# A change to a kernel

A Trainium2 kernel in raw Bass for eight cores. Each change is traced through the code before it is run; then its result is given, and at the end why.

## The inputs

From the reference program:

~~~python
kernel_name = 'mk_sandwich_d1_jaxref_1024_862c37'
def setup_inputs(seed: int = 0):
    np.random.seed(seed)
    _w = jnp.asarray
    def _L0_attn_setup():
        import jax, jax.numpy as jnp
        import numpy as np
        B, T = (4, 4096)
        D_MODEL, N_HEADS = (1024, 16)
        N_SINKS, WINDOW = (4, 512)
        D_HEAD = D_MODEL // N_HEADS
        key = jax.random.key(seed)
        k1, k2, k3, k4, k5 = jax.random.split(key, 5)
        s = D_MODEL ** (-0.5)
        x = jax.random.normal(k1, (B, T, D_MODEL), dtype=jnp.float32)
        Wq = jax.random.normal(k2, (D_MODEL, D_MODEL), dtype=jnp.float32) * s
        Wk = jax.random.normal(k3, (D_MODEL, D_MODEL), dtype=jnp.float32) * s
        Wv = jax.random.normal(k4, (D_MODEL, D_MODEL), dtype=jnp.float32) * s
        Wo = jax.random.normal(k5, (D_MODEL, D_MODEL), dtype=jnp.float32) * s
        return {'x': x, 'Wq': Wq, 'Wk': Wk, 'Wv': Wv, 'Wo': Wo}
    _L0_attn_in = _L0_attn_setup()
    def _L0_ffn_setup():
        import jax, jax.numpy as jnp
        import numpy as np
        def _bitlinear(x, w_latent):
            scale = jax.lax.stop_gradient(jnp.clip(jnp.mean(jnp.abs(w_latent), axis=1, keepdims=True), 1e-05, None))
            tern = jnp.clip(jnp.round(w_latent / scale), -1.0, 1.0)
            w = w_latent + jax.lax.stop_gradient(tern - w_latent)
            return x @ (w * scale).T
        key = jax.random.key(seed)
        ks = jax.random.split(key, 6)
        dim, hidden, rank = (1024, 4096, 16)
        B, S = (4, 4096)
        x = jax.random.normal(ks[0], (B, S, dim), dtype=jnp.float32)
        w_fc = 0.02 * jax.random.normal(ks[1], (hidden, dim), dtype=jnp.float32)
        w_proj = 0.02 * jax.random.normal(ks[2], (dim, hidden), dtype=jnp.float32)
        u = 0.02 * jax.random.normal(ks[3], (hidden, rank), dtype=jnp.float32)
        v = 0.02 * jax.random.normal(ks[4], (rank, dim), dtype=jnp.float32)
        fast_b = jax.random.normal(ks[5], (rank, rank), dtype=jnp.float32)
        gate = jnp.float32(0.05)
        return {'x': x, 'fast_b': fast_b, 'w_fc': w_fc, 'w_proj': w_proj, 'u': u, 'v': v, 'gate': gate}
    _L0_ffn_in = _L0_ffn_setup()
    _d = {
        "L0_attn_x": _L0_attn_in["x"],
        "L0_attn_Wq": _L0_attn_in["Wq"],
        "L0_attn_Wk": _L0_attn_in["Wk"],
        "L0_attn_Wv": _L0_attn_in["Wv"],
        "L0_attn_Wo": _L0_attn_in["Wo"],
        "L0_ffn_fast_b": _L0_ffn_in["fast_b"],
        "L0_ffn_w_fc": _L0_ffn_in["w_fc"],
        "L0_ffn_w_proj": _L0_ffn_in["w_proj"],
        "L0_ffn_u": _L0_ffn_in["u"],
        "L0_ffn_v": _L0_ffn_in["v"],
        "L0_ffn_gate": _L0_ffn_in["gate"],
    }
    _x0 = _d["L0_attn_x"]
    _d["L0_attn_x"] = jax.random.normal(jax.random.fold_in(jax.random.key(seed), 1), (2, 16384, 1024), dtype=_x0.dtype)
    del _x0
    return _d
~~~

## The kernel

This version passes the check below. Parts that the changes do not touch are left out, as marked.

~~~python
import numpy as np
from contextlib import ExitStack
import concourse.bass as bass
import concourse.mybir as mybir
from concourse.bass_utils import run_bass_kernel_spmd
F32 = mybir.dt.float32
BF16 = mybir.dt.bfloat16
FP8 = mybir.dt.float8e4
AF = mybir.ActivationFunctionType
ALU = mybir.AluOpType
AX = mybir.AxisListType
B, T, D = 2, 16384, 1024
HF, R = 4096, 16
NH, DH, SINKS, WIN, CTX = 16, 64, 4, 512, 516
CPB = 4
ACT_TOT = 516
ACT0 = T - ACT_TOT
NACT = ACT_TOT // CPB
NIN = ACT0 // CPB
TOK = NIN + NACT
EPS = 1e-5
NEG = -1.0e9
TT = 512
NTILE = TOK // TT
NSUB = TT // 128
NI = TOK // 128
ROWB = TOK - 256
DCN = D // 128
HCN = HF // 128
OCN = D // 128
NFU = HF // 128
NPU = OCN * 4
NUNIT = NFU + NPU
GRP = 4
NSLOT = 9
AHEAD = 7
NG = 6
GROWS = [128, 128, 128, 128, 128, 5]
CA, CB, CS, CN = 512, 640, 641, 645
T_QUAD = NG + 1
QSTEPS = 17
T_LAST = T_QUAD + 4 * QSTEPS
T_WO = T_LAST + 3
T_NORM = T_WO + 4
STEP_S = {3: 0, 8: 1, 11: 2, 14: 3}
STEP_T = {4: 0, 9: 1, 12: 2, 15: 3}
STEP_O = {7: 0, 10: 1, 13: 2, 16: 3}
def fc_step(j, hc):
    return 4 + 16 * (j - 1) + hc // 4
def proj_step(j, s, half):
    return s if j == 0 else 4 + 16 * (j - 1) + 8 + 2 * s + half
def build_nc():
    nc = bass.Bass("TRN2", target_bir_lowering=False)
    DI = lambda n, s: nc.dram_tensor(n, s, F32, kind="ExternalInput")
    t_x = DI("x", [TOK, D])
    t_ctx = DI("ctx", [CN, D])
    t_mw = DI("mw", [128, WIN])
    t_ms = DI("ms", [NH, SINKS])
    t_cvec = DI("cvec", [128, 8])
    t_id = DI("ident", [128, 128])
# ... lines 61 to 70 left out
    t_xa = nc.dram_tensor("xa", [NACT, D], F32, kind="Internal")
    t_out = nc.dram_tensor("out", [TOK, D], F32, kind="ExternalOutput")
    with ExitStack() as octx:
        sbuf = lambda n, s, dt: octx.enter_context(nc.sbuf_tensor(n, s, dt))
        s_fc = sbuf("Sfc", [128, DCN * HF], BF16)
        s_pj = sbuf("Spj", [128, HCN * D], FP8)
        hsc2 = sbuf("hsc2", [128, NFU], F32)
        oscb = sbuf("oscb", [128, D], F32)
        cvec = sbuf("cvecs", [128, 8], F32)
        identb = sbuf("identb", [128, 128], BF16)
# ... lines 81 to 99 left out
        with ExitStack() as pctx:
            psb = lambda n, s, dt: pctx.enter_context(nc.sbuf_tensor(n, s, dt))
# ... lines 102 to 112 left out
        with ExitStack() as actx:
            asb = lambda n, s, dt: actx.enter_context(nc.sbuf_tensor(n, s, dt))
            ctxT = asb("ctxT", [128, DCN * CN + 2], BF16)
            wsl = [asb(f"wsl{i}", [128, DCN * 256], BF16) for i in range(2)]
            QA = asb("QA", [128, 256], BF16)
            QB = asb("QB", [128, DCN * NH], BF16)
            KS = asb("KS", [128, DCN * SINKS], BF16)
            VS = asb("VS", [SINKS, D], BF16)
            mask = asb("mask", [128, WIN], BF16)
            msB = asb("msB", [NH, SINKS], F32)
            OT = asb("OT", [128, DCN * NACT + 2], BF16)
            ast6 = asb("ast6", [128, 12], F32)
            amv = asb("amv", [128, 16], F32)
            alv = asb("alv", [128, 8], F32)
            ars = asb("ars", [128, 8], F32)
            nmx = asb("nmx", [128, 4], F32)
            sB = asb("sB", [NH, 2 * SINKS], F32)
            pB = asb("pB", [NH, SINKS], BF16)
            pBT = asb("pBT", [SINKS, NH], BF16)
            with ExitStack() as lctx:
                lsb = lambda n, s, dt: lctx.enter_context(
                    nc.sbuf_tensor(n, s, dt))
                lrow = lsb("lrow", [128, D], F32)
                lnb = lsb("lnb", [128, D], BF16)
            with ExitStack() as kctx:
                ksb = lambda n, s, dt: kctx.enter_context(
                    nc.sbuf_tensor(n, s, dt))
                KT = ksb("KT", [128, 2 * WIN], BF16)
                Vt = ksb("Vt", [128, 4 * 256], BF16)
                Pb = ksb("Pb", [128, CTX], BF16)
                PT = ksb("PT", [128, 640], BF16)
            with ExitStack() as yctx:
                yB = yctx.enter_context(nc.sbuf_tensor("yB", [1, D], F32))
        fcb = [octx.enter_context(nc.psum_tensor(f"fcb{i}", [128, 512], F32))
               for i in range(3)]
        pjp = octx.enter_context(nc.psum_tensor("pjp", [128, 1024], F32))
        xp = octx.enter_context(nc.psum_tensor("xp", [128, 1024], F32))
        pt = octx.enter_context(nc.psum_tensor("pt", [128, 1024], BF16))
        pjb = [pjp[:, 0:512], pjp[:, 512:1024]]
        xh = [xp[:, 0:512], xp[:, 512:1024]]
        held = [xh[0], xh[1], fcb[0][:], fcb[1][:]]
        tbank = [b.bitcast(BF16) for b in pjb]
        xb = [b.bitcast(BF16) for b in xh]
        v3 = lambda t, w: t[:].rearrange("p (c t) -> p c t", t=w)
        sfc3 = v3(s_fc, HF)
# ... lines 158 to 170 left out
        def spj_cols(n):
            q, k = divmod(n - NFU, 4)
            return s_pj[:].rearrange("p (c o) -> p c o", o=D)[
                :, 8 * k:8 * k + 8, q * 128:q * 128 + 128]
        sem = lambda n: octx.enter_context(nc.semaphore(n))
# ... lines 176 to 179 left out
        d_idf = sem("d_idf")
        d_x0 = [sem("d_x00"), sem("d_x01")]
        d_stg = [sem(f"d_stg{i}") for i in range(NSLOT)]
        d_tr = [sem(f"d_tr{i}") for i in range(3)]
        d_xs = [sem("d_xs0"), sem("d_xs1")]
        d_xt = [sem("d_xt0"), sem("d_xt1")]
        d_xr = [sem("d_xr0"), sem("d_xr1")]
        d_out = [sem("d_out0"), sem("d_out1")]
        d_row = sem("d_row")
        d_msk = sem("d_msk")
        d_wt = [sem("d_wt0"), sem("d_wt1")]
        d_act = sem("d_act")
        d_xaw = sem("d_xaw")
        a_fbg = sem("a_fbg")
        p_g = sem("p_g")
        a_g = sem("a_g")
        a_abs = sem("a_abs")
        v_thr = sem("v_thr")
        v_us = sem("v_us")
        p_ut = sem("p_ut")
        a_ut = sem("a_ut")
        v_ab = sem("v_ab")
        p_lr = sem("p_lr")
        v_lr = sem("v_lr")
        p_un = sem("p_un")
# ... lines 205 to 211 left out
        v_lnr = sem("v_lnr")
        p_lt = sem("p_lt")
        a_lt = sem("a_lt")
        p_k = sem("p_k")
        a_k = sem("a_k")
        p_q = sem("p_q")
        a_q = sem("a_q")
        p_v = sem("p_v")
        a_v = sem("a_v")
        p_s = sem("p_s")
        v_mx = sem("v_mx")
        a_e = sem("a_e")
        v_pn = sem("v_pn")
        p_t = sem("p_t")
        a_t = sem("a_t")
        p_o = sem("p_o")
        a_o = sem("a_o")
        p_bt = sem("p_bt")
        a_bt = sem("a_bt")
        p_bo = sem("p_bo")
        a_bo = sem("a_bo")
        p_wo = sem("p_wo")
        a_wo = sem("a_wo")
        v_att = sem("v_att")
        p_fc = sem("p_fc")
        a_rl = sem("a_rl")
        v_r2 = sem("v_r2")
# ... lines 239 to 250 left out
        v_own = sem("v_own")
        a_own = sem("a_own")
        block = octx.enter_context(nc.Block())
        @block.sync
        def _(sync):
            def wload(n):
                m = n - NSLOT
                if m >= 0:
                    sync.wait_ge(v_ab, m + 1)
                    if m < NFU:
                        sync.dma_start_transpose(
                            sfc3[:, :, m * 128:m * 128 + 128], tern[m % 3][:]
                        ).then_inc(d_tr[m % 3], 16)
                if n < NFU:
                    src = t_wfc[n * 128:(n + 1) * 128, :]
                else:
                    q, k = divmod(n - NFU, 4)
                    src = t_wpj[q * 128:(q + 1) * 128, k * D:(k + 1) * D]
                sync.dma_start(stg[n % NSLOT][:], src).then_inc(
                    d_stg[n % NSLOT], 16)
            def load(dst, i, landed):
                if i >= NI - 2:
                    sync.wait_ge(d_xaw, 32)
                if i == NI - 1:
                    sync.dma_start(dst[:], t_xa[0:128, :]).then_inc(landed,
                                                                    16)
                    return
                sync.dma_start(dst[:], t_x[i * 128:(i + 1) * 128, :]
                               ).then_inc(landed, 16)
                if i == NI - 2:
                    sync.wait_ge(landed, 16 * (i // 2 + (landed is not
                                                         d_xs[0])))
                    sync.dma_start(dst[0:1, :], t_xa[128:129, :]
                                   ).then_inc(landed, 16)
            def after_norm1(i):
                if i >= NI:
                    return
                sync.wait_ge(v_xn, i + 1)
                if i % NSUB == 0:
                    sync.wait_ge(p_fc, HCN * (i // NSUB))
                s = i % NSUB
                sync.dma_start_transpose(
                    xnT3[:, :, s * 128:s * 128 + 128], xn[i % 2][:]
                ).then_inc(d_xt[i % 2], 16)
                if i + 2 < NI:
                    load(xs[i % 2], i + 2, d_xs[i % 2])
            def after_norm2(i):
                sync.wait_ge(v_out, i + 1)
                sync.dma_start(t_out[i * 128:(i + 1) * 128, :], yy[i % 2][:]
                               ).then_inc(d_out[i % 2], 16)
                if i + 2 < NI:
                    load(xr[i % 2], i + 2, d_xr[i % 2])
            load(xs[0], 0, d_xs[0])
            wload(0)
            load(xs[1], 1, d_xs[1])
            wload(1)
            wload(2)
            sync.dma_start(x0[0], t_x[256:384, :]).then_inc(d_x0[0], 16)
            wload(3)
            sync.dma_start(us[:], t_u[:, :]).then_inc(d_us, 16)
            sync.dma_start(x0[1], t_x[384:512, :]).then_inc(d_x0[1], 16)
            for n in range(4, 7):
                wload(n)
            sync.dma_start(identf[:], t_id[:, :]).then_inc(d_idf, 16)
            sync.wait_ge(v_xn, 1)
            wload(7)
            sync.wait_ge(v_xn, 2)
            for n in range(8, NUNIT):
                wload(n)
            sync.wait_ge(v_ab, NUNIT - 2)
            load(xs[0], 4, d_xs[0])
            sync.wait_ge(v_ab, NUNIT - 1)
            load(xs[1], 5, d_xs[1])
            sync.wait_ge(v_ab, NUNIT)
            load(xr[0], 0, d_xr[0])
            load(xr[1], 1, d_xr[1])
            for j in range(NTILE):
                i = NSUB * j
                if j > 0:
                    after_norm2(i - 1)
                after_norm1(i + 4)
                after_norm2(i)
                after_norm1(i + 5)
                after_norm2(i + 1)
                after_norm1(i + 6)
                after_norm1(i + 7)
                after_norm2(i + 2)
            after_norm2(NI - 1)
            sync.wait_ge(d_out[0], 16 * (NI // 2))
            sync.wait_ge(d_out[1], 16 * (NI // 2))
        @block.gpsimd
        def _(gp):
            def rows(g):
                if g > 0:
                    gp.wait_ge(v_lnr, g)
                gp.dma_start(lrow[0:GROWS[g], :],
                             t_ctx[g * 128:g * 128 + GROWS[g], :]
                             ).then_inc(d_row, 16)
            def weights(m, src):
                gp.dma_start(wsl[m % 2][:], src).then_inc(d_wt[m % 2], 16)
            piece = lambda t, q: t[q * 128:(q + 1) * 128, :]
            gp.dma_start(identb[:], t_id[:, :]).then_inc(d_cst, 16)
            gp.wait_ge(p_un, NPU)
            rows(0)
# ... lines 355 to 359 left out
            weights(1, piece(t_wq, 0))
            for g in range(3, NG):
                rows(g)
            for q in range(4):
                gp.wait_ge(p_k, 2 * q + 2)
                weights(3 * q + 2, piece(t_wv, q))
                gp.wait_ge(p_q, q + 1)
                weights(3 * q + 3, piece(t_wk, q + 1) if q < 3 else
                        piece(t_wo, 0))
                gp.wait_ge(p_v, 2 * q + 2)
                weights(3 * q + 4, piece(t_wq, q + 1) if q < 3 else
                        piece(t_wo, 1))
            gp.dma_start(xA, t_ctx[CA:CA + 128, :]).then_inc(d_act, 16)
# ... lines 373 to 383 left out
        def _(te):
            def turn(i):
                te.wait_ge(v_xn, i + 1)
                if i > 0:
                    te.wait_ge(a_xt, i)
                if i == 2:
                    te.wait_ge(a_ut, 1)
                for dc in range(DCN):
                    tr = te.transpose(pt[:, dc * 128:dc * 128 + 128],
                                      xn[i % 2][:, dc * 128:dc * 128 + 128],
                                      identb[:])
                tr.then_inc(p_xt, 1)
            def fc(j, hc):
# ... lines 397 to 399 left out
                elif n > 2:
                    te.wait_ge(v_r2, n - 2 - HCN)
                if j == 0:
                    te.wait_ge(d_tr[hc % 3], 16 * (hc // 3 + 1))
# ... lines 404 to 412 left out
            def proj_part(i, half, lo, hi, dst):
                j, s = divmod(i, NSUB)
                for hc in range(lo, hi):
                    if s == 0 and half == 0 and j == 0:
                        te.wait_ge(a_r2, hc + 1)
                    elif s == 0 and half == 0:
                        te.wait_ge(v_r2, HCN * (j - 1) + hc + 1)
                    mm = te.matmul(
                        dst,
# ... lines 422 to 426 left out
            def proj(i, half):
                n = 2 * i + half
                if i < NSUB:
                    if i > 1:
                        te.wait_ge(v_y, n - 3)
                    proj_part(i, 1, 0, HCN, pjb[i % 2]).then_inc(p_pj, 2)
                    return
                te.wait_ge(v_y, n - 1)
                proj_part(i, half, 0, HCN, pjb[half]).then_inc(p_pj, 1)
            def ut(g):
                te.wait_ge(v_us, g + 1)
                te.wait_ge(a_xt, NSUB if g > 0 else 2)
                if g > 0:
                    te.wait_ge(a_ut, g)
                for k in range(GRP):
                    c = ((g % 2) * GRP + k) * R
                    tr = te.transpose(pt[0:16, k * 128:k * 128 + 128],
                                      usd[:, c:c + R], identb[:])
                tr.then_inc(p_ut, 1)
            def low_rank(n):
                g, k = divmod(n, GRP)
                c = ((g % 2) * GRP + k) * 128
                te.wait_ge(a_ut, g + 1)
                for half in range(2):
                    if n > 0:
                        te.wait_ge(v_lr, 2 * (n - 1) + half + 1)
                    te.matmul(xh[half], uTs[0:16, c:c + 128],
                              gfold[0:16, half * 512:half * 512 + 512],
                              start=True, stop=True).then_inc(p_lr, 1)
            def unit(n):
                if n > NFU + 1:
                    te.wait_ge(a_ev, n - NFU - 1)
                te.wait_ge(v_ab, n + 1)
                for blk in range(DCN):
                    cols = slice(blk * 128, blk * 128 + 128)
                    mm = te.transpose(tbank[n % 2][:, cols],
                                      tern[n % 3][:, cols], identb[:])
                mm.then_inc(p_un, 1)
            def out_scale(q):
                if q == 0:
                    te.wait_ge(d_idf, 16)
                    te.wait_ge(a_rl, HCN)
                if q == 4:
                    te.wait_ge(a_osc, 1)
                te.wait_ge(v_thr, NFU // GRP + q + 1)
                te.matmul(fcb[2][:, (q % 4) * 128:(q % 4) * 128 + 128],
                          thr[:, NFU + q:NFU + q + 1].broadcast_to((128, 128)),
                          identf[:], start=True, stop=True).then_inc(p_osc, 1)
            def wt(m):
                te.wait_ge(d_wt[m % 2], 16 * (m // 2 + 1))
                return wsl[m % 2]
            def ln_turn(g):
# ... lines 479 to 482 left out
                elif g == 1:
                    te.wait_ge(v_y, 3)
                else:
                    te.wait_ge(a_lt, g - 1)
                for dc in range(DCN):
                    tr = te.transpose(xb[g % 2][:, dc * 128:dc * 128 + n],
                                      lnb[0:n, dc * 128:dc * 128 + 128],
                                      identb[0:n, 0:n])
                tr.then_inc(p_lt, 1)
            def keys(q, k):
                w = wt(3 * q)
                if k == 0:
                    if q == 0:
                        te.wait_ge(a_lt, NG)
                    else:
                        te.wait_ge(a_t, 4 * q)
                elif q > 0:
                    te.wait_ge(a_o, 2 * q)
                for dc in range(DCN):
                    mm = te.matmul(
                        xh[k], w[:, dc * 256 + k * 128:
                                 dc * 256 + k * 128 + 128],
                        ctxT3[:, dc, 0:WIN],
                        start=(dc == 0), stop=(dc == DCN - 1))
                if k == 1:
                    te.wait_ge(a_k, 2 * q + 1)
                    for kk in range(2):
                        for dc in range(DCN):
# ... lines 511 to 520 left out
                for lo, n, at in ((CA, 128, 0), (CB, 1, 256)):
                    for kk in range(2):
                        for dc in range(DCN):
                            mm = te.matmul(
                                xh[0][:, at + kk * n:at + kk * n + n],
                                w[:, dc * 256 + kk * 128:
                                  dc * 256 + kk * 128 + 128],
                                ctxT3[:, dc, lo:lo + n],
                                start=(dc == 0), stop=(dc == DCN - 1))
                mm.then_inc(p_q, 1)
            def values(q, k):
                w = wt(3 * q + 2)
                if k == 1:
                    te.wait_ge(a_t, 4 * q + 1)
                for kk in range(2):
                    lo = (2 * k + kk) * 128
                    for dc in range(DCN):
                        mm = te.matmul(
                            xh[1 - k][:, kk * 256:kk * 256 + 256],
                            ctxT3[:, dc, lo:lo + 128],
                            w[:, dc * 256:dc * 256 + 256],
                            start=(dc == 0), stop=(dc == DCN - 1))
                if k == 1:
                    te.wait_ge(a_v, 2 * q + 1)
                    for dc in range(DCN):
                        mm = te.matmul(
                            xh[1][0:SINKS, 0:256], ctxT3[:, dc, CS:CN],
                            w[:, dc * 256:dc * 256 + 256],
                            start=(dc == 0), stop=(dc == DCN - 1))
                mm.then_inc(p_v, 1)
            def scores(h):
                q, k = divmod(h, 4)
                r = slice(64 * (h % 2), 64 * (h % 2) + 64)
                te.wait_ge(a_q, q + 1)
                if h == 0:
                    te.wait_ge(d_msk, 32)
                if k > 0:
                    te.wait_ge(a_t, h)
                if k == 1:
                    te.wait_ge(a_v, 2 * q + 2)
                if k == 2:
                    te.wait_ge(a_o, 2 * q + 1)
                qa = QA[r, (k // 2) * 128:(k // 2) * 128 + 128]
                te.matmul(xh[0], identb[:], mask[:], start=True, stop=False)
                te.matmul(xh[0], qa, KT[r, (k // 2) * WIN:
                                        (k // 2) * WIN + WIN],
                          start=False, stop=True)
                te.matmul(xh[1][:, 0:SINKS], qa,
                          KS[r, (h // 2) * 4:(h // 2) * 4 + 4],
                          start=True, stop=True).then_inc(p_s, 1)
            def turn_p(h):
                te.wait_ge(v_pn, h + 1)
                for kc in range(4):
                    te.transpose(xb[0][:, kc * 128:kc * 128 + 128],
                                 Pb[:, kc * 128:kc * 128 + 128], identb[:])
                te.transpose(xb[0][0:SINKS, 512:640], Pb[:, WIN:CTX],
                             identb[:]).then_inc(p_t, 1)
            def weighted(h):
                q, k = divmod(h, 4)
                r = slice(64 * (h % 2), 64 * (h % 2) + 64)
                te.wait_ge(a_t, h + 1)
                if k == 0:
                    te.wait_ge(a_v, 2 * q + 2)
                for kc in range(4):
                    te.matmul(xh[1][r, 128:256],
                              Vt[:, kc * 256 + k * 64:kc * 256 + k * 64 + 64],
                              PT[:, kc * 128:kc * 128 + 128],
                              start=(kc == 0), stop=False)
                te.matmul(xh[1][r, 128:256], VS[:, h * 64:h * 64 + 64],
                          PT[0:SINKS, 512:640],
                          start=False, stop=True).then_inc(p_o, 1)
            def row_scores():
                te.wait_ge(a_t, NH)
                for c in range(DCN):
                    mm = te.matmul(xh[0][0:NH, 0:SINKS],
                                   QB[:, c * NH:c * NH + NH],
                                   KS[:, c * 4:c * 4 + 4],
                                   start=(c == 0), stop=(c == DCN - 1))
                mm.then_inc(p_s, 1)
            def row_turn():
                te.wait_ge(v_pn, NH + 1)
                te.transpose(xb[0][0:SINKS, 0:NH], pB[:],
                             identb[0:NH, 0:NH]).then_inc(p_bt, 1)
            def row_weighted():
                te.wait_ge(a_bt, 1)
                te.wait_ge(a_o, 8)
                for c in range(DCN):
                    mm = te.matmul(xh[1][:, c * NH:c * NH + NH],
                                   VS[:, c * 128:c * 128 + 128], pBT[:],
                                   start=True, stop=True)
                mm.then_inc(p_bo, 1)
# ... lines 612 to 627 left out
            def attend(t):
                if 1 <= t <= NG:
                    ln_turn(t - 1)
                elif T_QUAD <= t < T_LAST:
                    q, s = divmod(t - T_QUAD, QSTEPS)
                    if s < 2:
                        keys(q, s)
                    elif s == 2:
                        queries(q)
                    elif s in (5, 6):
                        values(q, s - 5)
                    elif s in STEP_S:
                        scores(4 * q + STEP_S[s])
                    elif s in STEP_T:
                        turn_p(4 * q + STEP_T[s])
                    else:
                        weighted(4 * q + STEP_O[s])
                elif t == T_LAST:
                    row_scores()
                elif t == T_LAST + 1:
                    row_turn()
                elif t == T_LAST + 2:
                    row_weighted()
                elif T_WO <= t < T_WO + 4:
                    outputs(t - T_WO)
            te.wait_ge(d_cst, 16)
            te.wait_ge(a_fbg, 1)
            te.wait_ge(d_w, 48)
# ... lines 656 to 667 left out
            low_rank(1)
            te.wait_ge(a_xt, NSUB)
            for n in range(NUNIT):
                if n >= NFU:
                    unit(n)
                if n % GRP == 1 and n + 3 < NFU:
                    ut(n // GRP + 1)
                if 2 <= n < HCN + 2:
                    fc(0, n - 2)
                if n == 0:
# ... lines 678 to 707 left out
        def _(sc):
            own = [0]
            def settled(inst):
                own[0] += 1
                inst.then_inc(a_own, 1)
                sc.wait_ge(a_own, own[0])
            def rstd(dst, tmp, var):
                n = var.shape[0]
                settled(sc.activation(tmp, var, AF.Ln, bias=eps_p[0:n, :]))
                return sc.activation(dst, tmp, AF.Exp, scale=-0.5)
            def rstd1(i):
                sc.wait_ge(v_x1, i + 1)
                rstd(rs1[:, i:i + 1], lv1[:, i:i + 1],
                     mv1[:, 2 * i + 1:2 * i + 2]).then_inc(a_x1, 1)
            def rstd2(i):
                sc.wait_ge(v_y2, i + 1)
                rstd(rs2[:, i:i + 1], lv2[:, i:i + 1],
                     mv2[:, 2 * i + 1:2 * i + 2]).then_inc(a_y2, 1)
            def turned(i):
                s = i % NSUB
                sc.wait_ge(p_xt, i + 1)
                sc.activation(xnT3[:, :, s * 128:s * 128 + 128],
                              pt[:].rearrange("p (c t) -> p c t", t=128),
                              AF.Copy).then_inc(a_xt, 1)
            def relu(j, hc):
                n = HCN * j + hc
                if 1 < n < HCN + 2:
                    sc.wait_ge(a_r2, n - 1)
                elif n > 1:
                    sc.wait_ge(v_r2, n - 1 - HCN)
                sc.wait_ge(p_fc, n + 1)
                sc.activation(rpp[n % 2][:], fcb[n % 3][:, 0:TT], AF.Relu,
                              scale=(hsc2 if j > 0 else thr)[:, hc:hc + 1]
                              ).then_inc(a_rl, 1)
            def square(hc):
                sc.wait_ge(a_rl, hc + 1)
                sc.activation(r2[:, hc * TT:(hc + 1) * TT], rpp[hc % 2][:],
                              AF.Square).then_inc(a_r2, 1)
            def abssum(n):
                sc.wait_ge(d_stg[n % NSLOT], 16 * (n // NSLOT + 1))
                if n > 0:
                    sc.wait_ge(a_abs, n)
                sc.activation(absd[:], stg[n % NSLOT][:], AF.Abs,
                              accum_out=wsum[:, n:n + 1]).then_inc(a_abs, 1)
            def evac(n):
                sc.wait_ge(p_un, n - NFU + 1)
                sc.activation(spj_cols(n),
                              tbank[n % 2].rearrange("p (c t) -> p c t",
                                                     t=128),
                              AF.Copy, saturate=False).then_inc(a_ev, 1)
            def out_scale(half):
                sc.wait_ge(p_osc, 4 * half + 4)
                sc.activation(oscb[:, half * 512:half * 512 + 512],
                              fcb[2][:, 0:512], AF.Copy,
                              scale=8.0).then_inc(a_osc, 1)
            def ut_copy(g):
                if g > 1:
                    sc.wait_ge(p_lr, 2 * GRP * (g - 1))
                sc.wait_ge(p_ut, g + 1)
                sc.activation(uTs[0:16, (g % 2) * 512:(g % 2) * 512 + 512],
                              pt[0:16, 0:512], AF.Copy).then_inc(a_ut, 1)
            def norm_rstd(g, n):
                sc.wait_ge(v_lst, g + 1)
                rstd(ars[0:n, g:g + 1], alv[0:n, g:g + 1],
                     amv[0:n, 2 * g + 1:2 * g + 2]).then_inc(a_lrs, 1)
            def ln_turned(g):
                n = GROWS[g]
                sc.wait_ge(p_lt, g + 1)
                sc.activation(
                    ctxT3[:, :, g * 128:g * 128 + n],
                    xb[g % 2].rearrange("p (c t) -> p c t", t=128)[:, :, 0:n],
                    AF.Copy).then_inc(a_lt, 1)
            def keys(q, k):
                sc.wait_ge(p_k, 2 * q + k + 1)
                cp = sc.activation(KT[:, k * WIN:k * WIN + WIN], xh[k],
                                   AF.Copy)
                if k == 1:
                    cp = sc.activation(KS[:, q * 8:q * 8 + 8], xh[0][:, 0:8],
                                       AF.Copy)
                cp.then_inc(a_k, 1)
            def queries(q):
                sc.wait_ge(p_q, q + 1)
                if q == 0:
                    sc.wait_ge(v_zero, 1)
                sc.activation(QA[:], xh[0][:, 0:256], AF.Copy)
                for e in range(2):
                    r = slice(64 * e, 64 * e + 64)
                    at = 36 * q + e
                    cp = sc.activation(QB[r, at:at + 19:18],
                                       xh[0][r, 256:258], AF.Copy)
                cp.then_inc(a_q, 1)
            def values(q, k):
                sc.wait_ge(p_v, 2 * q + k + 1)
                cp = sc.activation(Vt[:, k * 512:k * 512 + 512], xh[1 - k],
                                   AF.Copy)
                if k == 1:
                    cp = sc.activation(VS[:, q * 256:q * 256 + 256],
                                       xh[1][0:SINKS, 0:256], AF.Copy)
                cp.then_inc(a_v, 1)
            def scores(h):
                sc.wait_ge(v_mx, h + 1)
                sc.activation(Pb[:], xp[:, 0:CTX], AF.Exp, scale=0.125,
                              bias=nmx[:, 1:2],
                              accum_out=nmx[:, 2:3]).then_inc(a_e, 1)
            def turn_p(h):
                sc.wait_ge(p_t, h + 1)
                sc.activation(PT[:, 0:512], xb[0][:, 0:512], AF.Copy)
                sc.activation(PT[0:SINKS, 512:640], xb[0][0:SINKS, 512:640],
                              AF.Copy).then_inc(a_t, 1)
            def weighted(h):
                if h % 2 == 1:
                    sc.wait_ge(p_o, h + 1)
                    sc.activation(OT3[:, h // 2, 0:128], xh[1][:, 128:256],
                                  AF.Copy).then_inc(a_o, 1)
            def row_scores():
                sc.wait_ge(v_mx, NH + 1)
                sc.activation(sB[:, 4:8], sB[:, 0:4], AF.Exp, scale=0.125,
                              bias=nmx[0:NH, 1:2],
                              accum_out=nmx[0:NH, 2:3]).then_inc(a_e, 1)
            def row_turn():
                sc.wait_ge(p_bt, 1)
                sc.activation(pBT[:], xb[0][0:SINKS, 0:NH],
                              AF.Copy).then_inc(a_bt, 1)
            def row_weighted():
                sc.wait_ge(p_bo, 1)
                for e in range(2):
                    r = slice(64 * e, 64 * e + 64)
                    cp = sc.activation(
                        OT3[r, :, 128:129],
                        xh[1][r, e:e + 127:18].unsqueeze(2), AF.Copy)
                cp.then_inc(a_bo, 1)
            def outputs(p):
                if p % 2 == 1:
                    cols = slice((p // 2) * 512, (p // 2) * 512 + 512)
                    sc.wait_ge(p_wo, p + 1)
                    sc.activation(yA[:, cols], xh[0], AF.Copy)
                    sc.activation(yB[:, cols], xh[1][0:1, :],
                                  AF.Copy).then_inc(a_wo, 1)
            def attend(t):
                if t <= NG:
                    if t < NG:
                        norm_rstd(t, GROWS[t])
                    if t > 0:
                        ln_turned(t - 1)
                elif t < T_LAST:
                    q, s = divmod(t - T_QUAD, QSTEPS)
                    if s < 2:
                        keys(q, s)
                    elif s == 2:
                        queries(q)
                    elif s in (5, 6):
                        values(q, s - 5)
                    elif s in STEP_S:
                        scores(4 * q + STEP_S[s])
                    elif s in STEP_T:
                        turn_p(4 * q + STEP_T[s])
                    else:
                        weighted(4 * q + STEP_O[s])
                elif t == T_LAST:
                    row_scores()
                elif t == T_LAST + 1:
                    row_turn()
                elif t == T_LAST + 2:
                    row_weighted()
                elif t < T_WO + 4:
                    outputs(t - T_WO)
                elif t == T_NORM:
                    norm_rstd(NG, 128)
                elif t == T_NORM + 1:
                    norm_rstd(NG + 1, 1)
            sc.dma_start(cvec[:], t_cvec[:, :]).then_inc(d_cv, 16)
            sc.dma_start(fbTf[:], t_fbT[:, :]).then_inc(d_w, 16)
# ... lines 880 to 885 left out
            sc.wait_ge(d_w, 48)
            sc.activation(fbTg[:], fbTf[:], AF.Copy,
                          scale=gatef[0:16, 0:1]).then_inc(a_fbg, 1)
            rstd1(1)
            abssum(1)
# ... lines 891 to 896 left out
            sc.activation(gfold[:], pjp[0:16, :], AF.Copy,
                          scale=0.5).then_inc(a_g, 1)
            ut_copy(0)
            turned(2)
# ... lines 901 to 940 left out
        def _(ve):
            own = [0]
            def settled(inst):
                own[0] += 1
                inst.then_inc(v_own, 1)
                ve.wait_ge(v_own, own[0])
            def rows1(i):
                return x0[i - 2] if i in (2, 3) else xs[i % 2][:]
            def stats1(i):
                if i in (2, 3):
                    ve.wait_ge(d_x0[i - 2], 16)
                else:
                    ve.wait_ge(d_xs[i % 2], 16 * (i // 2 + (i < 2))
                               + (16 if i == NI - 2 else 0))
                if i > 0:
                    ve.wait_ge(v_x1, i)
                ve.bn_stats(st6[:, 0:6], rows1(i)[:, 0:512])
                settled(ve.bn_stats(st6[:, 6:12], rows1(i)[:, 512:1024]))
                ve.bn_aggr(mv1[:, 2 * i:2 * i + 2], st6[:]).then_inc(v_x1, 1)
            def apply1(i):
                ve.wait_ge(a_x1, i + 1)
                if 1 < i < 6:
                    ve.wait_ge(p_xt, i - 1)
                elif i > 1:
                    ve.wait_ge(d_xt[i % 2], 16 * (i // 2 - 2))
                ve.tensor_scalar(xn[i % 2][:], rows1(i),
                                 mv1[:, 2 * i:2 * i + 1], rs1[:, i:i + 1],
                                 ALU.subtract, ALU.mult).then_inc(v_xn, 1)
            def norm1(i):
                stats1(i)
                apply1(i)
            def scaled(i, half):
# ... lines 973 to 982 left out
                ve.tensor_tensor(yy[i % 2][:, cols], src, oscb[:, cols],
                                 ALU.mult).then_inc(v_y, 1)
                ve.wait_ge(v_y, n + 1)
                if half == 0 and i > 0:
# ... lines 987 to 989 left out
            def stats2(i):
                ve.wait_ge(v_st, 2 * i + 2)
                ve.bn_aggr(mv2[:, 2 * i:2 * i + 2], s2[:]).then_inc(v_y2, 1)
            def norm2(i):
                ve.wait_ge(a_y2, i + 1)
                settled(ve.tensor_scalar(yy[i % 2][:], yy[i % 2][:],
                                         mv2[:, 2 * i:2 * i + 1],
                                         rs2[:, i:i + 1],
                                         ALU.subtract, ALU.mult))
            def plus_x(i):
                ve.wait_ge(d_xr[i % 2], 16 * (i // 2 + 1)
                           + (16 if i == NI - 2 else 0))
                ve.tensor_tensor(yy[i % 2][:], yy[i % 2][:], xr[i % 2][:],
                                 ALU.add).then_inc(v_out, 1)
            def square(j, hc):
                n = HCN * j + hc
                ve.wait_ge(a_rl, n + 1)
                ve.tensor_tensor(r2[:, hc * TT:(hc + 1) * TT],
                                 fcb[n % 3][:, 0:TT], rpp[n % 2][:],
                                 ALU.mult).then_inc(v_r2, 1)
            def group(g):
                ve.wait_ge(a_abs, GRP * g + GRP)
                c = slice(GRP * g, GRP * g + GRP)
                if g < NFU // GRP:
# ... lines 1014 to 1017 left out
                    ve.tensor_tensor(hsc2[:, c], thr[:, c], thr[:, c],
                                     ALU.mult).then_inc(v_thr, 1)
                    settled(ve.reciprocal(rthr[:, c], thr[:, c]))
                    if g > 1:
                        ve.wait_ge(p_ut, g - 1)
                    ve.tensor_tensor(
# ... lines 1024 to 1026 left out
                        rthr[:, c].unsqueeze(2).broadcast_to((128, GRP, R)),
                        ALU.mult).then_inc(v_us, 1)
                else:
                    q = NFU + g - NFU // GRP
# ... lines 1031 to 1035 left out
                    ve.tensor_scalar(nthr[:, q:q + 1], thr[:, q:q + 1], -1.0,
                                     None, ALU.mult).then_inc(v_thr, 1)
                ve.wait_ge(v_thr, g + 1)
            def cut(n):
# ... lines 1040 to 1058 left out
                else:
                    settled(ve.tensor_scalar(below[n % 2][:],
                                             stg[n % NSLOT][:],
                                             nthr[:, c:c + 1], None,
                                             ALU.is_lt))
                ve.scalar_tensor_tensor(tern[n % 3][:], stg[n % NSLOT][:],
# ... lines 1065 to 1067 left out
            def stats(g, src):
                n = src.shape[0]
                ve.bn_stats(ast6[0:n, 0:6], src[:, 0:512])
                settled(ve.bn_stats(ast6[0:n, 6:12], src[:, 512:1024]))
                ve.bn_aggr(amv[0:n, 2 * g:2 * g + 2],
                           ast6[0:n, :]).then_inc(v_lst, 1)
                ve.wait_ge(a_lrs, g + 1)
            def ln(g):
                n = GROWS[g]
                if g == 0:
                    ve.memset(QB[:], 0.0).then_inc(v_zero, 1)
                ve.wait_ge(d_row, 16 * (g + 1))
                stats(g, lrow[0:n, :])
                if g > 0:
                    ve.wait_ge(p_lt, g)
                ve.tensor_scalar(lnb[0:n, :], lrow[0:n, :],
                                 amv[0:n, 2 * g:2 * g + 1],
                                 ars[0:n, g:g + 1], ALU.subtract,
                                 ALU.mult).then_inc(v_lnr, 1)
            def scores(h):
                ve.wait_ge(p_s, h + 1)
                settled(ve.reduce_max(nmx[:, 0:1], xp[:, 0:CTX], axis=AX.X,
                                      negate=True))
                ve.tensor_scalar(nmx[:, 1:2], nmx[:, 0:1], 0.125, None,
                                 ALU.mult).then_inc(v_mx, 1)
                ve.wait_ge(a_e, h + 1)
                settled(ve.reciprocal(nmx[:, 3:4], nmx[:, 2:3]))
                ve.tensor_scalar(Pb[:], Pb[:], nmx[:, 3:4], None,
                                 ALU.mult).then_inc(v_pn, 1)
            def row_scores():
                ve.wait_ge(p_s, NH + 1)
                ve.wait_ge(d_msk, 32)
                settled(ve.tensor_tensor(sB[:, 0:4], xh[0][0:NH, 0:SINKS],
                                         msB[:], ALU.add))
                settled(ve.reduce_max(nmx[0:NH, 0:1], sB[:, 0:4], axis=AX.X,
                                      negate=True))
                ve.tensor_scalar(nmx[0:NH, 1:2], nmx[0:NH, 0:1], 0.125, None,
                                 ALU.mult).then_inc(v_mx, 1)
                ve.wait_ge(a_e, NH + 1)
                settled(ve.reciprocal(nmx[0:NH, 3:4], nmx[0:NH, 2:3]))
                ve.tensor_scalar(pB[:], sB[:, 4:8], nmx[0:NH, 3:4], None,
                                 ALU.mult).then_inc(v_pn, 1)
            def residual(k, y, x):
                n = y.shape[0]
                g = NG + k
                ve.wait_ge(a_wo, 2)
                stats(g, y)
                settled(ve.tensor_scalar(y, y, amv[0:n, 2 * g:2 * g + 1],
                                         ars[0:n, g:g + 1], ALU.subtract,
                                         ALU.mult))
                ve.wait_ge(d_act, 16 * (k + 1))
                ve.tensor_tensor(y, y, x, ALU.add).then_inc(v_att, 1)
            def attend(t):
                if t < NG:
                    ln(t)
                elif T_QUAD <= t < T_LAST:
                    q, s = divmod(t - T_QUAD, QSTEPS)
                    if s in STEP_S:
                        scores(4 * q + STEP_S[s])
                elif t == T_LAST:
                    row_scores()
                elif t == T_NORM:
                    residual(0, yA, xA)
                elif t == T_NORM + 1:
                    residual(1, yB[:], xB)
# ... lines 1133 to 1188 left out
def _stage_inputs(L0_attn_x, Wq, Wk, Wv, Wo, fast_b, w_fc, w_proj, u, v, gate):
    x = np.ascontiguousarray(np.asarray(L0_attn_x, dtype=np.float32))
    def _stw(W):
        W = np.asarray(W, np.float32)
        return np.ascontiguousarray(
            W.reshape(DCN, 128, 4, 256).transpose(2, 1, 0, 3).reshape(
                512, DCN * 256))
    shared = {
# ... lines 1197 to 1207 left out
        "cvec": np.tile(np.array([[1.0, 0.5, -0.5, EPS, 2.0, -1.0, 0, 0]],
# ... lines 1209 to 1212 left out
    for core in range(8):
# ... lines 1214 to 1239 left out
    for core in range(8):
# ... lines 1241 to 1249 left out
~~~

## The check

Each version is built for the chip and then run in the instruction-level simulator with its race detector on. The run must end, and the outputs must be finite and agree with the reference within bounds. A version can fail by a data race, a semaphore race, a deadlock, NaN or inf, wrong values, a read of memory that it has not written, or a refusal by the build. The simulator fills memory that was never written with NaN and refuses most reads of bytes that still belong to an earlier tile. The race detector takes semaphore waits and drains, with what follows from them, as order. Queue order serves between TensorE's matmuls and transposes, except in the row-tile case below; on another engine it does not order a compute instruction's write after an earlier compute instruction's read, whatever the distance. It also counts as data races, when nothing orders them, two engines on one PSUM bank and 32-partition quadrant, reads included; two matmuls from different row tiles of one tiling mode into one bank and quadrant; and two Pool instructions in which different Q7 cores both read or both write the same 16 partitions, the cores being counted from each operand's start partition. A wait on an engine's compute instruction covers its earlier compute instructions. Most reads of SBUF or PSUM bytes last written under another tensor's name are refused, padding included.

## Change 1, to the kernel above

~~~diff
--- before.py
+++ after.py
@@ -43,7 +43,6 @@
 T_WO = T_LAST + 3
 T_NORM = T_WO + 4
 STEP_S = {3: 0, 8: 1, 11: 2, 14: 3}
-STEP_T = {4: 0, 9: 1, 12: 2, 15: 3}
 STEP_O = {7: 0, 10: 1, 13: 2, 16: 3}
 def fc_step(j, hc):
     return 4 + 16 * (j - 1) + hc // 4
@@ -139,7 +138,7 @@
                     nc.sbuf_tensor(n, s, dt))
                 KT = ksb("KT", [128, 2 * WIN], BF16)
                 Vt = ksb("Vt", [128, 4 * 256], BF16)
-                Pb = ksb("Pb", [128, CTX], BF16)
+                Pb = ksb("Pb", [128, 640], BF16)
                 PT = ksb("PT", [128, 640], BF16)
             with ExitStack() as yctx:
                 yB = yctx.enter_context(nc.sbuf_tensor("yB", [1, D], F32))
@@ -189,6 +188,8 @@
         d_msk = sem("d_msk")
         d_wt = [sem("d_wt0"), sem("d_wt1")]
         d_act = sem("d_act")
+        d_pt = sem("d_pt")
+        v_pad = sem("v_pad")
         d_xaw = sem("d_xaw")
         a_fbg = sem("a_fbg")
         p_g = sem("p_g")
@@ -222,8 +223,6 @@
         v_mx = sem("v_mx")
         a_e = sem("a_e")
         v_pn = sem("v_pn")
-        p_t = sem("p_t")
-        a_t = sem("a_t")
         p_o = sem("p_o")
         a_o = sem("a_o")
         p_bt = sem("p_bt")
@@ -300,6 +299,18 @@
                                ).then_inc(d_out[i % 2], 16)
                 if i + 2 < NI:
                     load(xr[i % 2], i + 2, d_xr[i % 2])
+            def attend(t):
+                q, s = divmod(t - T_QUAD, QSTEPS)
+                if 0 <= q < 4 and s in STEP_S:
+                    h = 4 * q + STEP_S[s]
+                    sync.wait_ge(v_pn, h + 1)
+                    if h > 0:
+                        sync.wait_ge(p_o, h)
+                    else:
+                        sync.wait_ge(v_pad, 1)
+                    sync.dma_start_transpose(
+                        PT[:].rearrange("p (c t) -> p c t", t=128), Pb[:]
+                    ).then_inc(d_pt, 16)
             load(xs[0], 0, d_xs[0])
             wload(0)
             load(xs[1], 1, d_xs[1])
@@ -327,14 +338,20 @@
             for j in range(NTILE):
                 i = NSUB * j
                 if j > 0:
+                    attend(fc_step(j, 3))
                     after_norm2(i - 1)
-                after_norm1(i + 4)
-                after_norm2(i)
-                after_norm1(i + 5)
-                after_norm2(i + 1)
-                after_norm1(i + 6)
-                after_norm1(i + 7)
-                after_norm2(i + 2)
+                    for hc in range(7, HCN, 4):
+                        attend(fc_step(j, hc))
+                for s in range(NSUB):
+                    if s < 3:
+                        after_norm1(i + 4 + s)
+                        if s == 2:
+                            after_norm1(i + 7)
+                    if j > 0:
+                        attend(proj_step(j, s, 0))
+                        attend(proj_step(j, s, 1))
+                    if s < 3:
+                        after_norm2(i + s)
             after_norm2(NI - 1)
             sync.wait_ge(d_out[0], 16 * (NI // 2))
             sync.wait_ge(d_out[1], 16 * (NI // 2))
@@ -495,7 +512,7 @@
                     if q == 0:
                         te.wait_ge(a_lt, NG)
                     else:
-                        te.wait_ge(a_t, 4 * q)
+                        te.wait_ge(a_e, 4 * q)
                 elif q > 0:
                     te.wait_ge(a_o, 2 * q)
                 for dc in range(DCN):
@@ -530,8 +547,7 @@
                 mm.then_inc(p_q, 1)
             def values(q, k):
                 w = wt(3 * q + 2)
-                if k == 1:
-                    te.wait_ge(a_t, 4 * q + 1)
+                te.wait_ge(a_e, 4 * q + 1)
                 for kk in range(2):
                     lo = (2 * k + kk) * 128
                     for dc in range(DCN):
@@ -555,7 +571,7 @@
                 if h == 0:
                     te.wait_ge(d_msk, 32)
                 if k > 0:
-                    te.wait_ge(a_t, h)
+                    te.wait_ge(a_e, h)
                 if k == 1:
                     te.wait_ge(a_v, 2 * q + 2)
                 if k == 2:
@@ -568,17 +584,10 @@
                 te.matmul(xh[1][:, 0:SINKS], qa,
                           KS[r, (h // 2) * 4:(h // 2) * 4 + 4],
                           start=True, stop=True).then_inc(p_s, 1)
-            def turn_p(h):
-                te.wait_ge(v_pn, h + 1)
-                for kc in range(4):
-                    te.transpose(xb[0][:, kc * 128:kc * 128 + 128],
-                                 Pb[:, kc * 128:kc * 128 + 128], identb[:])
-                te.transpose(xb[0][0:SINKS, 512:640], Pb[:, WIN:CTX],
-                             identb[:]).then_inc(p_t, 1)
             def weighted(h):
                 q, k = divmod(h, 4)
                 r = slice(64 * (h % 2), 64 * (h % 2) + 64)
-                te.wait_ge(a_t, h + 1)
+                te.wait_ge(d_pt, 16 * (h + 1))
                 if k == 0:
                     te.wait_ge(a_v, 2 * q + 2)
                 for kc in range(4):
@@ -590,7 +599,7 @@
                           PT[0:SINKS, 512:640],
                           start=False, stop=True).then_inc(p_o, 1)
             def row_scores():
-                te.wait_ge(a_t, NH)
+                te.wait_ge(a_e, NH)
                 for c in range(DCN):
                     mm = te.matmul(xh[0][0:NH, 0:SINKS],
                                    QB[:, c * NH:c * NH + NH],
@@ -638,9 +647,7 @@
                         values(q, s - 5)
                     elif s in STEP_S:
                         scores(4 * q + STEP_S[s])
-                    elif s in STEP_T:
-                        turn_p(4 * q + STEP_T[s])
-                    else:
+                    elif s in STEP_O:
                         weighted(4 * q + STEP_O[s])
                 elif t == T_LAST:
                     row_scores()
@@ -806,14 +813,11 @@
                 cp.then_inc(a_v, 1)
             def scores(h):
                 sc.wait_ge(v_mx, h + 1)
-                sc.activation(Pb[:], xp[:, 0:CTX], AF.Exp, scale=0.125,
+                if h > 0:
+                    sc.wait_ge(d_pt, 16 * h)
+                sc.activation(Pb[:, 0:CTX], xp[:, 0:CTX], AF.Exp, scale=0.125,
                               bias=nmx[:, 1:2],
                               accum_out=nmx[:, 2:3]).then_inc(a_e, 1)
-            def turn_p(h):
-                sc.wait_ge(p_t, h + 1)
-                sc.activation(PT[:, 0:512], xb[0][:, 0:512], AF.Copy)
-                sc.activation(PT[0:SINKS, 512:640], xb[0][0:SINKS, 512:640],
-                              AF.Copy).then_inc(a_t, 1)
             def weighted(h):
                 if h % 2 == 1:
                     sc.wait_ge(p_o, h + 1)
@@ -859,9 +863,7 @@
                         values(q, s - 5)
                     elif s in STEP_S:
                         scores(4 * q + STEP_S[s])
-                    elif s in STEP_T:
-                        turn_p(4 * q + STEP_T[s])
-                    else:
+                    elif s in STEP_O:
                         weighted(4 * q + STEP_O[s])
                 elif t == T_LAST:
                     row_scores()
@@ -1090,10 +1092,13 @@
                                       negate=True))
                 ve.tensor_scalar(nmx[:, 1:2], nmx[:, 0:1], 0.125, None,
                                  ALU.mult).then_inc(v_mx, 1)
+                if h == 0:
+                    ve.wait_ge(p_lt, NG)
+                    ve.memset(Pb[:, CTX:640], 0.0).then_inc(v_pad, 1)
                 ve.wait_ge(a_e, h + 1)
                 settled(ve.reciprocal(nmx[:, 3:4], nmx[:, 2:3]))
-                ve.tensor_scalar(Pb[:], Pb[:], nmx[:, 3:4], None,
-                                 ALU.mult).then_inc(v_pn, 1)
+                ve.tensor_scalar(Pb[:, 0:CTX], Pb[:, 0:CTX], nmx[:, 3:4],
+                                 None, ALU.mult).then_inc(v_pn, 1)
             def row_scores():
                 ve.wait_ge(p_s, NH + 1)
                 ve.wait_ge(d_msk, 32)
~~~

### Trace

1. Hunks in order.
   - `STEP_T` is removed.
   - `Pb` grows from 516 to 640 bf16 columns.
   - `d_pt` and `v_pad` are added; `p_t` and `a_t` are removed.
   - Sync gains `attend(t)`, a DMA transpose of `Pb` into `PT`, and its tile loop is re-laid around it.
   - TensorE: `keys`, `values`, `scores` and `row_scores` wait on `a_e` in place of `a_t`. `turn_p` goes. `weighted` waits `d_pt`.
   - ScalarE: Exp writes `Pb[:, 0:CTX]` after a `d_pt` wait; `turn_p` goes.
   - VectorE: at head 0 it clears `Pb[:, CTX:640]` after `p_lt >= NG`; the scaling narrows to `0:CTX`.

2. Space and placement. `KT` takes bytes 0-2047 of the inner region, `Vt` 2048-4095, `Pb` 4096-5375 and `PT` 5376-6655. Before, the sizes summed to 6408, so their sum grows by 248 bytes. The attention part before `KT` sums to 10324 + 8192 + 512 + 256 + 64 + 2048 + 1024 + 16 + 2068 + 48 + 64 + 32 + 32 + 16 + 32 + 8 + 32 = 24768, and about 31.4 KB with `PT`. The preparation scope appears to overlay it. The declarations are left out, so the total cannot be formed, but growth is small.

3. Is the transpose legal? The Trainium skill's DMA page asks for HWDGE, a 2-byte dtype, a partition count that is a multiple of 16, an SBUF destination and 32-byte alignment. Sync issues it, bf16, with 128 partitions. 4096 and 5376 are multiples of 32, so `Pb` and `PT` stay aligned relative to `KT`'s base. The base itself follows left-out declarations.

4. Is the layout right? The passing weight path transposes a `[128, 1024]` tile into a `(p, c, t)` view. Here 640 = 5 x 128, so `PT[p, c*128+t] = Pb[t, c*128+p]`. `weighted` reads `PT[:, kc*128:...]` for four chunks and `PT[0:SINKS, 512:640]` for sinks in columns 512..515. These are the values the five TensorE transposes gave.

5. Are all bytes the DMA reads written under the name `Pb`? Columns 0-515 come from Exp and the scaling, 516-639 from the memset. The bytes lie over `lnb`, whose last readers are the LN transposes. `ve.wait_ge(p_lt, NG)` with NG = 6 covers all six. Head 0 waits `v_pad >= 1`; later heads find the pad untouched. This closes, and the same chain covers the first DMA write to `PT` over `lnb`.

6. `Pb` reuse. Exp(h) waits `d_pt >= 16*h`: head 1 waits 16, head 8 waits 128, head 15 waits 240. DMA h waits `v_pn >= h+1`, after the scaling. The scaling waits `a_e >= h+1`. Exp cannot overwrite bytes still being read.

7. Can two DMAs fill `d_pt` together? DMA h needs `v_pn` h+1, which needs Exp h, which needs `d_pt >= 16h`. One is in flight at most, so partial increments cannot mix. The same queue issues the other visible transposes; no second transposing stream appears in the printed lines.

8. `PT` reuse. DMA h waits `p_o >= h`, so `weighted(0..h-1)` are complete: head 5 waits 5. `weighted(h)` waits `d_pt >= 16*(h+1)`: 16, 96, 256 for heads 0, 5, 15. Closed.

9. PSUM after the removal of `a_t`. `scores(h)` writes both `xp` banks once `a_e >= h`. Exp(h-1) waited `v_mx`, so the maximum had been read too. `values(q,0)` used to be protected by `turn_p`'s `v_pn` wait; now `te.wait_ge(a_e, 4*q+1)` stands for both k. `keys(q,0)` writes only `xh[0]` after `a_e >= 4q`; `keys(q,1)` waits `a_o >= 2q` for `xh[1]`. The OT copy at head 4q+1 is covered by `a_o` in `scores` at k = 2. `weighted(h)` follows Exp(h) through `d_pt`. `row_scores` writes `xh[0]` after `a_e >= 16`.

10. `nmx` lost the route through `v_pn` and `turn_p`. Reciprocal(h+1) writes `nmx[:,3:4]`, which scaling(h) read. It waits `a_e >= h+2`; Exp(h+1) waits `d_pt >= 16(h+1)`, and that DMA waited `v_pn >= h+1`. Ordered. For the final row, the visible `weighted(15)` wait of 256 precedes the `row_scores` matmuls on TensorE, so `p_s` 17 carries `v_pn` 16. `nmx[:,0:2]` are ordered by `v_mx` and `a_e`; `nmx[:,2:3]` by the settled reciprocal before the next `v_mx`.

11. Does sync reach every head? NTILE = 8. For j = 1 the calls give t = 4, then 5..11, then 12..19; each later j adds 16. Score steps are 10, 15, 18, 21; 27, 32, 35, 38; 44, 49, 52, 55; 61, 66, 69, 72. Tiles 1 to 5 cover 4..83, each once and ascending. Negative q and q = 4 are excluded by `0 <= q < 4`.

12. Can sync's in-order waits close a cycle? VectorE and TensorE now depend on sync.
    - t = 10 sits in the fc part with only `after_norm2(i-1)` before it.
    - t = 44 sits behind `after_norm1(i+4)`, whose `p_fc` wait needs the fc work of that tile, mapped before step 44. The head's `weighted` is at 48.
    - t = 15 sits behind `after_norm2(i)`; `weighted` is at 17.
    - t = 18 sits behind `after_norm2(i+2)`; `weighted` is at 20, in the next tile.

13. The tightest places are t = 32, behind `after_norm1(i+7)` in tile 2, with `weighted` at 34 and the next scores at 35; and t = 21 and 69, behind `after_norm2(i-1)`, with `weighted` at 23 and 71. A cycle needs VectorE's norm1(i+7) to follow work of step 34 or 35, or `plus_x(i-1)` to follow step 23 or 71. The engine loops holding those positions are left out. The relative order of all norm calls is unchanged, and `apply1(i+7)` needs the transpose of i+5, issued at s = 1. No printed line closes a cycle, nor does one fully rule it out.

14. The tail loads that wait `d_xaw >= 32` first occur in `after_norm1(28)`, in tile 6 at t >= 84. The last transpose is at 72 and the last residual at 83, so sync does not hold attention back there.

15. Weighing: no race, unwritten read or wrong index was found. The riskiest new access is the DMA transpose of the single `Pb` buffer, closed by `sc.wait_ge(d_pt, 16 * h)` together with `sync.wait_ge(v_pn, h + 1)` and `p_o`. The remaining risk is a queue cycle at t = 32, 21 or 69 through unseen loop positions, then the base alignment. The forecast is a pass.

Verdict before the run: it passes the check (chance of passing: 77 in 100).

### Result

The version passed the check. It also gave the right result on a Trainium2 chip.

## Why change 1 passed

A near version failed with a data race:

~~~text
PsumBankConflict: PSUM bank conflict (core 0): PE WRITE(xp) and the earlier DVE READ(xp) both use PSUM bank 6, partitions 0-31, and nothing orders them: the earlier instruction is DVE instruction #435 and engine PE is only synchronized with DVE instructions through #434.
Prior Instruction I-9178 : DVE TensorReduce out=[dt.float32@nmx_set:[[4, 128], [1, 1]]] in=[dt.float32@xp_set:[[1024, 128], [1, 516]]] op=AluOpType.max axis=AxisListType.X negate=True  update:S[v_own]++1
[cut]
~~~

From that version to this one:

~~~diff
--- before.py
+++ after.py
@@ -548,6 +548,5 @@
             def values(q, k):
                 w = wt(3 * q + 2)
-                if k == 1:
-                    te.wait_ge(a_e, 4 * q + 1)
+                te.wait_ge(a_e, 4 * q + 1)
                 for kk in range(2):
                     lo = (2 * k + kk) * 128
~~~

The easiest place to break is `values(q, 0)`. It writes `xh[1]`, the upper bank of `xp`. VectorE's `reduce_max` for head 4q reads `xp[:, 0:CTX]`, 516 columns, so it reaches four columns into that bank, and Exp reads the same span.

In the passing kernel, TensorE ran `turn_p(4q)` between `scores(4q)` and `values(q, 0)`. Its `te.wait_ge(v_pn, h + 1)` covered both reads. The change removes `turn_p`, so `te.wait_ge(a_e, 4*q+1)` now stands ahead of the matmuls for both k. Exp of head 4q follows `sc.wait_ge(v_mx, h + 1)`, so `a_e` at 4q+1 means that the maximum and Exp have both finished.

The near version kept that wait under `if k == 1`. Its message names a PE write to `xp` in bank 6 against a DVE TensorReduce over 516 columns, with PE synchronized only through DVE #434, one before #435. The PE instruction is not named; it is likely the first `values(q, 0)` matmul. The bank rule is stated by the check, the message and the Trainium skill's PSUM page.

`Pb` and `PT` reuse is closed by `sc.wait_ge(d_pt, 16 * h)`, `sync.wait_ge(v_pn, h + 1)` and `sync.wait_ge(p_o, h)`.

The trace in hindsight. The forecast was right. Step 9 decided it: it says that `values(q,0)` "used to be protected by `turn_p`'s `v_pn` wait" and names the replacing line, exactly where the near version failed. Step 15 ranks the `Pb` transpose as riskiest instead, though its closing lines do hold.

Recounted: 24768 bytes and growth 248 as plain sums of sizes, NTILE 8, the sixteen score steps from 10 to 72, and `d_pt` targets 16, 96 and 256.

Step 2's total and step 3's base alignment rested on left-out declarations, and step 13's queue cycle on left-out engine loops. The pass settles those for the build and the simulator. The correct chip result supports alignment and progress there for the run made.

To carry over. When a change removes a step from TensorE's queue, list the waits inside it and check that the next write to each PSUM bank still waits for every VectorE and ScalarE read of that bank. Include reads that cross a bank boundary by only a few columns.
